# Retiming the last sequences' routing and row scatters around the start of the expert phase

A Trainium2 kernel in raw Bass, reviewed for correctness before it was run.

## The reference

~~~python
import numpy as np
import jax
import jax.numpy as jnp
def _softmax(x, axis=-1):
    return jax.nn.softmax(x, axis=axis)
def _gelu(x):
    return jax.nn.gelu(x, approximate=True)
def _silu(x):
    return jax.nn.silu(x)
def _sigmoid(x):
    return jax.nn.sigmoid(x)
def _layernorm(x, axis=-1, eps=1e-05):
    m = jnp.mean(x, axis=axis, keepdims=True)
    v = jnp.var(x, axis=axis, keepdims=True)
    return (x - m) / jnp.sqrt(v + eps)
def _scatter_add(tgt, idx, src, axis=0):
    return tgt.at[idx].add(src)
def _segment_sum(src, seg, n):
    return jax.ops.segment_sum(src, seg, n)
kernel_name = 'mk_seq_postln_d1_jaxref_r8_889007'
def setup_inputs(seed: int=0):
    np.random.seed(seed)
    _w = jnp.asarray
    def _L0_attn_setup():
        import jax, jax.numpy as jnp
        import numpy as np
        D_MODEL = 128
        N_HEADS = 16
        LAMBDA = 0.5
        EPS = 1e-09
        key = jax.random.key(seed)
        ks = jax.random.split(key, 5)
        B, L, D = (2, 256, D_MODEL)
        scale = 1.0 / np.sqrt(D)
        return {'x': jax.random.normal(ks[0], (B, L, D), dtype=jnp.float32), 'Wq': jax.random.normal(ks[1], (D, D), dtype=jnp.float32) * scale, 'bq': jnp.zeros((D,), dtype=jnp.float32), 'Wk': jax.random.normal(ks[2], (D, D), dtype=jnp.float32) * scale, 'bk': jnp.zeros((D,), dtype=jnp.float32), 'Wv': jax.random.normal(ks[3], (D, D), dtype=jnp.float32) * scale, 'bv': jnp.zeros((D,), dtype=jnp.float32), 'Wo': jax.random.normal(ks[4], (D, D), dtype=jnp.float32) * scale, 'bo': jnp.zeros((D,), dtype=jnp.float32)}
    _L0_attn_in = _L0_attn_setup()
    def _L0_ffn_setup():
        import jax, jax.numpy as jnp
        import numpy as np
        JITTER_EPS = 0.01
        def phi_routing(logits, jitter_eps=JITTER_EPS):
            m, sel = jax.lax.top_k(logits, 2)
            T, E = logits.shape
            m1 = m[:, :1]
            factor1 = jnp.maximum(jnp.abs(logits), m1)
            mask1 = (m1 - logits) / factor1 > 2.0 * jitter_eps
            p1 = jax.nn.softmax(jnp.where(mask1, -jnp.inf, logits), axis=-1)
            mult1 = jnp.take_along_axis(p1, sel[:, :1], axis=-1)
            m2 = m[:, 1:2]
            factor2 = jnp.maximum(jnp.abs(logits), m2)
            mask2 = (m2 - logits) / factor2 > 2.0 * jitter_eps
            drop_top1 = jnp.arange(E)[None, :] == sel[:, :1]
            p2 = jax.nn.softmax(jnp.where(mask2 | drop_top1, -jnp.inf, logits), axis=-1)
            mult2 = jnp.take_along_axis(p2, sel[:, 1:2], axis=-1)
            return (jnp.concatenate([mult1, mult2], axis=-1), sel)
        key = jax.random.key(seed)
        k = jax.random.split(key, 5)
        B, S, H, F, E = (1, 64, 128, 512, 8)
        return {'hidden_states': jax.random.normal(k[0], (B, S, H), jnp.float32), 'gate_w': jax.random.normal(k[1], (E, H), jnp.float32) * 0.02, 'w1': jax.random.normal(k[2], (E, F, H), jnp.float32) * 0.02, 'w2': jax.random.normal(k[3], (E, H, F), jnp.float32) * 0.02, 'w3': jax.random.normal(k[4], (E, F, H), jnp.float32) * 0.02}
    _L0_ffn_in = _L0_ffn_setup()
    _d = {'L0_attn_x': _L0_attn_in['x'], 'L0_attn_Wq': _L0_attn_in['Wq'], 'L0_attn_bq': _L0_attn_in['bq'], 'L0_attn_Wk': _L0_attn_in['Wk'], 'L0_attn_bk': _L0_attn_in['bk'], 'L0_attn_Wv': _L0_attn_in['Wv'], 'L0_attn_bv': _L0_attn_in['bv'], 'L0_attn_Wo': _L0_attn_in['Wo'], 'L0_attn_bo': _L0_attn_in['bo'], 'L0_ffn_gate_w': _L0_ffn_in['gate_w'], 'L0_ffn_w1': _L0_ffn_in['w1'], 'L0_ffn_w2': _L0_ffn_in['w2'], 'L0_ffn_w3': _L0_ffn_in['w3']}
    _x0 = _d['L0_attn_x']
    _d['L0_attn_x'] = jax.random.normal(jax.random.fold_in(jax.random.key(seed), 1), (16, 512, 128), dtype=_x0.dtype)
    del _x0
    return _d
def reference(L0_attn_x, L0_attn_Wq, L0_attn_bq, L0_attn_Wk, L0_attn_bk, L0_attn_Wv, L0_attn_bv, L0_attn_Wo, L0_attn_bo, L0_ffn_gate_w, L0_ffn_w1, L0_ffn_w2, L0_ffn_w3):
    def _L0_attn_ref(x, Wq, bq, Wk, bk, Wv, bv, Wo, bo):
        import jax, jax.numpy as jnp
        import numpy as np
        D_MODEL = 128
        N_HEADS = 16
        LAMBDA = 0.5
        EPS = 1e-09
        B, L, D = x.shape
        H = N_HEADS
        dk = D // H
        def heads(y):
            return y.reshape(B, L, H, dk).transpose(0, 2, 1, 3)
        Q = heads(x @ Wq.T + bq)
        K = heads(x @ Wk.T + bk)
        V = heads(x @ Wv.T + bv)
        scores = jnp.einsum('bhqd,bhkd->bhqk', Q, K) / jnp.sqrt(jnp.float32(dk))
        probs = jax.nn.softmax(scores, axis=-1)
        intervened = probs.at[:, :, :, 0].set(0.0)
        denom = jnp.clip(intervened.sum(axis=-1, keepdims=True), 1e-09, None)
        intervened = intervened / denom
        combined = probs + LAMBDA * (intervened - probs)
        attn_out = jnp.einsum('bhqk,bhkd->bhqd', combined, V)
        attn_out = attn_out.transpose(0, 2, 1, 3).reshape(B, L, D)
        return attn_out @ Wo.T + bo
    def _L0_ffn_ref(hidden_states, gate_w, w1, w2, w3):
        import jax, jax.numpy as jnp
        import numpy as np
        JITTER_EPS = 0.01
        def phi_routing(logits, jitter_eps=JITTER_EPS):
            m, sel = jax.lax.top_k(logits, 2)
            T, E = logits.shape
            m1 = m[:, :1]
            factor1 = jnp.maximum(jnp.abs(logits), m1)
            mask1 = (m1 - logits) / factor1 > 2.0 * jitter_eps
            p1 = jax.nn.softmax(jnp.where(mask1, -jnp.inf, logits), axis=-1)
            mult1 = jnp.take_along_axis(p1, sel[:, :1], axis=-1)
            m2 = m[:, 1:2]
            factor2 = jnp.maximum(jnp.abs(logits), m2)
            mask2 = (m2 - logits) / factor2 > 2.0 * jitter_eps
            drop_top1 = jnp.arange(E)[None, :] == sel[:, :1]
            p2 = jax.nn.softmax(jnp.where(mask2 | drop_top1, -jnp.inf, logits), axis=-1)
            mult2 = jnp.take_along_axis(p2, sel[:, 1:2], axis=-1)
            return (jnp.concatenate([mult1, mult2], axis=-1), sel)
        B, S, H = hidden_states.shape
        E = w1.shape[0]
        x = hidden_states.reshape(-1, H)
        logits = x @ gate_w.T
        routing_weights, selected = phi_routing(logits)
        T = x.shape[0]
        wte = jnp.zeros((T, E), x.dtype).at[jnp.arange(T)[:, None], selected].add(routing_weights)
        out = jnp.zeros_like(x)
        for e in range(E):
            h = jax.nn.silu(x @ w1[e].T) * (x @ w3[e].T)
            out = out + wte[:, e:e + 1] * (h @ w2[e].T)
        return out.reshape(B, S, H)
    x = L0_attn_x
    x = _layernorm(x + _L0_attn_ref(x, L0_attn_Wq, L0_attn_bq, L0_attn_Wk, L0_attn_bk, L0_attn_Wv, L0_attn_bv, L0_attn_Wo, L0_attn_bo), axis=-1)
    x = _layernorm(x + _L0_ffn_ref(x, L0_ffn_gate_w, L0_ffn_w1, L0_ffn_w2, L0_ffn_w3), axis=-1)
    return x
_drawn_inputs = setup_inputs
def setup_inputs(seed=0):
    import zlib
    import numpy as np
    out = dict(_drawn_inputs(seed))
    spreads = {'L0_attn_bq': (0.0, 0.756),
     'L0_attn_bk': (0.0, 0.8),
     'L0_attn_bv': (0.0, 0.1),
     'L0_attn_bo': (0.0, 0.1)}
    factors = {'L0_ffn_gate_w': 3.968, 'L0_ffn_w1': 3.481, 'L0_ffn_w2': 3.463, 'L0_ffn_w3': 3.464}
    for name, (base, spread) in spreads.items():
        noise = np.random.default_rng([zlib.crc32(name.encode()), seed]).standard_normal(out[name].shape)
        drawn = base * np.exp(spread * noise) if base else spread * noise
        out[name] = jnp.asarray(drawn.astype(out[name].dtype))
    for name, factor in factors.items():
        out[name] = (out[name] * factor).astype(out[name].dtype)
    return out
~~~

## The kernel before

This version passed the check below.

Parts that the change does not touch are left out, as marked.

~~~python
from contextlib import ExitStack
import numpy as np
import concourse.bass as bass
from concourse import mybir
P = 128
NB, L, D = 16, 512, 128
NH = 16
DK = D // NH
NT = NB * L
QC = L // P
HG = 4
NG = NH // HG
VW = 32
PARTS = 3
KR = PARTS * PARTS * DK
MR = 2
E, F = 8, 512
FC = F // P
HALVES = 2
TK = HALVES * P
REGION = NT + TK
FULL = 2 * NT // TK - (E - 1)
TILES = FULL + (2 * NT - FULL * TK) // P + E - 1
ROUTED = NB - 3
FIRST = 2 * ROUTED * L // TK - (E - 1)
ROW = 132
SKIP = 1 << 20
EPS = 1e-5
JITTER2 = 0.02
SCALE = float(1.0 / np.sqrt(np.float32(DK)))
BIG = 3.0e38
def layer(nc, xT, x, wqT, wkT, wvT, woT, bq, bk, bv, bo, gateT, w1T, w3T, w2T, out):
    f32, bf16, i32 = mybir.dt.float32, mybir.dt.bfloat16, mybir.dt.int32
    ALU, ACT, AXX = mybir.AluOpType, mybir.ActivationFunctionType, mybir.AxisListType.X
    parts_d = nc.dram_tensor("parts_d", [2, 2, PARTS, DK, NH * L], bf16).ap()
    x1_d = nc.dram_tensor("x1_d", [NT, D], f32).ap()
    y_d = nc.dram_tensor("y_d", [NT, D], f32).ap()
    rows_d = nc.dram_tensor("rows_d", [E * REGION + E * TK, ROW], f32).ap()
# ... lines 39 to 43 left out
    with ctx:
        def sb(name, shape, dt=f32):
            return ctx.enter_context(nc.sbuf_tensor(name + "_sb", shape, dt))
        def sem(name):
            return ctx.enter_context(nc.semaphore(name))
        regions = [sb(f"region{n}", [P, E * F]) for n in range(4)]
        QS = [regions[n][:, :].bitcast(bf16).rearrange("p (h q) -> p h q", h=NH) for n in (0, 1)]
        KS = [regions[n][:, :].bitcast(bf16).rearrange("p (h q) -> p h q", h=NH) for n in (2, 3)]
        W1, W3, W2 = regions[0], regions[2], regions[1]
        pt_flat = [sb(f"probs{n}", [P, HG * QC * L]) for n in range(2)]
        PT = [t[:, :].rearrange("p (j c q) -> p j c q", j=HG, c=QC) for t in pt_flat]
# ... lines 55 to 66 left out
        VE = [sb(f"values{n}", [P, QC, NH, VW]) for n in range(2)]
# ... lines 68 to 71 left out
        TN = sb("TN", [P, NG, L // VW, VW])
# ... lines 73 to 83 left out
        LL = sb("logits", [P, 2, QC, E])
# ... lines 85 to 89 left out
        H = sb("H", [P, 2, QC, E])
# ... lines 91 to 102 left out
        XE = [sb(f"sent{n}", [P, QC, 2, ROW]) for n in range(2)]
# ... lines 104 to 115 left out
        def psum(name, banks):
            return ctx.enter_context(nc.psum_tensor(name, [P, banks, L], f32))
# ... lines 118 to 122 left out
        RING, YRING = 6, 3
        values_flat = VE[0][:, :, :, :].rearrange("p c h v -> p (c h v)")
        XG = [values_flat[:, n * HALVES * ROW:(n + 1) * HALVES * ROW].rearrange("p (w r) -> p w r", w=HALVES)
              for n in range(RING)]
        parts_flat = [t[:, :, :].rearrange("p t q -> p (t q)").bitcast(f32) for t in qk_parts]
        XGT = [parts_flat[1][:, n * TK:(n + 1) * TK] for n in range(2)]
        at = 0
        SG = [carve(0, at + n * FC * TK, FC * TK).rearrange("p (c q) -> p c q", c=FC) for n in range(2)]
        at += 2 * FC * TK
        HH = [carve(0, at + n * FC * TK, FC * TK).rearrange("p (c q) -> p c q", c=FC) for n in range(2)]
        at += 2 * FC * TK
        YO = [carve(0, at + n * TK, TK).rearrange("p (w d) -> p w d", w=HALVES) for n in range(YRING)]
# ... lines 135 to 140 left out
        FRING = 5
# ... lines 142 to 165 left out
        s_rt, s_expd, s_offs = sem("route_step"), sem("expd_done"), sem("offsets_step")
        s_sent_step, s_scattered = sem("sent_x"), sem("scattered")
        s_tab, s_tab_done = sem("table_step"), sem("table_done")
        s_ends, s_pad = sem("expert_ends"), sem("padding_stored")
# ... lines 170 to 180 left out
        UNITS, STEPS = NB * NG, 2 * QC
        PERIODS = range(-3 * NG, NB * NG)
# ... lines 183 to 186 left out
        BEHIND = {(0, 5): ("px", -2), (1, 3): ("v", 1), (2, 2): ("wo", -1),
                  (3, 1): ("q", 3), (3, 4): ("xt", -1), (3, 5): ("k", 3), (3, 6): ("gl", -1)}
        ROUTE = {(0, 1): 0, (0, 2): 1, (0, 3): 2, (0, 4): 3, (1, 1): 4, (1, 6): 5}
        ring_at, ring_count = {}, 0
        for p in PERIODS:
            for k in range(STEPS):
                if is_unit(p):
                    ring_at["st", p, 2 * k] = ring_count
                    ring_at["st", p, 2 * k + 1] = ring_count + 1
                    ring_count += 2
                if k == 1 and is_unit(p + 1):
                    ring_at["mT", p + 1] = ring_count
                    ring_count += 1
# ... lines 200 to 204 left out
        TAIL_RING = {(1, 1): ("px", NB - 2), (3, 0): ("wo", NB - 1), (5, 1): ("xt", NB - 1),
                     (6, 0): ("gl", NB - 1), (8, 1): ("px", NB - 1)}
        TAIL = ring_count
# ... lines 208 to 218 left out
        def halves(t):
            return HALVES if t < FULL else 1
        def rows_in(t):
            return s_xg[t % RING], 16 * (t // RING + 1)
        def rows_out(t):
# ... lines 224 to 226 left out
        SPARE, SENT = 16, 16 * 2 * QC
        NORM, LN, RT, SENT_STEPS, OFFS = 6, 2 * QC, 20, 4, QC + 1
        block = ctx.enter_context(nc.Block())
        @block.sync
        def _(sp):
# ... lines 232 to 254 left out
                sp.dma_start(parts_d[b % 2, which].rearrange("t d (h q) -> (d h) t q", q=L),
                             qk_parts[which][:, :, :]).then_inc(s_parts_stored[which], 16)
            def load_qk(u):
                b, g = divmod(u, NG)
                if g == 0:
                    sp.wait_ge(s_parts_stored[0], 16 * (b + 1))
                    sp.wait_ge(s_parts_stored[1], 16 * (b + 1))
                if is_unit(u - 2 * NG):
                    sp.wait_ge(s_ring_ready, ring_at["st", u - 2 * NG, 15] + 1)
                else:
                    sp.wait_ge(s_ones, b % 2 + 1)
                heads = slice(HG * g * L, HG * (g + 1) * L)
                stored_q, stored_k = (parts_d[b % 2, which][:, :, heads] for which in range(2))
                s_loaded = qk_loaded(u)[0]
                for a in range(PARTS):
                    rows = slice(PARTS * DK * a, PARTS * DK * (a + 1))
                    sp.dma_start(QS[b % 2][rows, HG * g:HG * (g + 1), :],
                                 stored_q[a].unsqueeze(1).to_broadcast([DK, PARTS, HG * L])).then_inc(s_loaded, 16)
                    sp.dma_start(KS[b % 2][rows, HG * g:HG * (g + 1), :],
                                 stored_k.rearrange("t d q -> d t q")).then_inc(s_loaded, 16)
            def move_negmax(u):
                b, g = divmod(u, NG)
                sp.wait_ge(s_m_split, u + 1)
                for t in range(MR):
                    sp.dma_start(QS[b % 2][KR + t:KR + t + 1, HG * g:HG * (g + 1), :]
                                 .rearrange("o h (c q) -> o (h c) q", c=QC),
                                 negmax_parts[u % 2][:, t, :]).then_inc(s_m_loaded[u % 2], 16)
            def zero_y(b):
                sp.dma_start(y_b[b], padrow[:, 0:D].unsqueeze(1).to_broadcast([P, QC, D])).then_inc(s_zeroed, 16)
            def store_x1(b):
                sp.wait_ge(s_xn, b + 1)
                sp.dma_start(x1_b[b], xn[:, :, :]).then_inc(s_x1_stored, 16)
            def load_weights(u, s_loaded, *weights):
                sp.wait_ge(s_ring_ready, ring_at["st", u, 15] + 1)
                words = slice(E * F // NG * (u % NG), E * F // NG * (u % NG + 1))
                for dst, src in weights:
                    sp.dma_start(dst[:, words], src[:, words]).then_inc(s_loaded, 16)
            for p in PERIODS:
                b, g = divmod(p, NG)
                if is_unit(p + 1):
                    move_negmax(p + 1)
                if g == 0 and is_seq(b - 1):
                    load_x(b - 1)
                if g == 1 and is_seq(b + 2):
                    store_parts(b + 2, 0)
                if g == 2:
                    if is_seq(b + 2):
                        store_parts(b + 2, 1)
                    if 0 < b + 3 < NB:
                        load_xT(b + 3)
                if is_unit(p + 6):
                    load_qk(p + 6)
                if g == 3:
                    if is_seq(b - 1):
                        store_x1(b - 1)
                        if b == 1:
                            sp.wait_ge(s_const, 1)
                        zero_y(b - 1)
                if UNITS - 2 * NG < p <= UNITS - NG:
                    load_weights(p - 1, s_w13, (W1, w1T), (W3, w3T))
                elif p > UNITS - NG:
                    load_weights(p - 1, s_w2, (W2, w2T))
            def pad_ends():
                sp.wait_ge(s_ends, 1)
                for e in range(E):
                    end = sp.value_load(end_i[0:1, e:e + 1], min_val=0, max_val=E * REGION - TK)
                    sp.dma_start(rows_d[bass.ds(end, TK), :].rearrange("(w p) r -> p w r", w=HALVES),
                                 padrow[:, :].unsqueeze(1).to_broadcast([P, HALVES, ROW])).then_inc(s_pad, 16)
            load_x(NB - 1)
            sp.wait_ge(s_scattered, SPARE + SENT * ROUTED)
            sp.wait_ge(s_tab_done, 1)
            sp.wait_ge(s_pv_ready, UNITS - NG)
            for t in range(TILES):
                if t == RING:
                    load_weights(UNITS - 1, s_w2, (W2, w2T))
                elif t == RING + 5:
                    store_x1(NB - 1)
                    zero_y(NB - 1)
                elif t == RING + 16:
                    pad_ends()
                elif t == FIRST:
                    sp.wait_ge(s_scattered, SPARE + SENT * NB)
                    sp.wait_ge(s_pad, 16 * E)
                    sp.wait_ge(s_tab_done, 3)
                if t >= RING:
                    sp.wait_ge(*rows_out(t - RING))
                row = sp.value_load(row0_i[0:1, t:t + 1], min_val=0, max_val=E * REGION + (E - 1) * TK)
                sp.dma_start(XG[t % RING][:, 0:halves(t), :], rows_d[bass.ds(row, P * halves(t)), :]
                             .rearrange("(w p) r -> p w r", p=P)).then_inc(s_xg[t % RING], 16)
            for t in range(TILES - YRING, TILES):
                sp.wait_ge(*rows_out(t))
            sp.wait_ge(s_pv_ready, UNITS)
            def final_load(b):
                if b >= FRING:
                    sp.wait_ge(s_f_sum, b - FRING + 1)
                sp.dma_start(X1[b % FRING], x1_f[b]).then_inc(s_f_in[b % FRING], 16)
                sp.dma_start(Y0[b % FRING], y_f[b]).then_inc(s_f_in[b % FRING], 16)
            def final_store(b):
                sp.wait_ge(s_f_norm, b + 1)
                sp.dma_start(out_f[b], RES[b % FRING]).then_inc(s_f_stored[b % FRING], 16)
            for b in range(FRING):
                final_load(b)
            for b in range(NB):
                if b + FRING < NB:
                    final_load(b + FRING)
                final_store(b)
            for b in range(NB - FRING, NB):
                sp.wait_ge(s_f_stored[b % FRING], 16 * (b // FRING + 1))
        @block.tensor
        def _(pe):
            def ring_bank(*what):
                n = ring_at[what]
                if n >= 3:
                    pe.wait_ge(s_ring_done, n - 2 if n < TAIL else n)
                return bank_of(n)
            def maxima(u, k):
                b, g = divmod(u, NG)
                n = STEPS * u + k
                if n >= 2:
                    pe.wait_ge(s_mx_done, n - 1)
                if k == 0:
                    pe.wait_ge(*qk_loaded(u))
                h = HG * g + k // 2
                for i in range(2):
                    c = 2 * (k % 2) + i
                    last = nc.tensor.matmul(mx_ps[n % 2][:, i, :], QS[b % 2][0:KR, h, P * c:P * (c + 1)],
                                            KS[b % 2][0:KR, h, :], start=True, stop=True)
                last.then_inc(s_mx_ready, 1)
            def scores(u, i):
                b, g = divmod(u, NG)
                h, c = HG * g + i // QC, i % QC
                bank = ring_bank("st", u, i)
                if i == 0:
                    pe.wait_ge(s_m_loaded[u % 2], 16 * MR * (u // 2 + 1))
                nc.tensor.matmul(bank, KS[b % 2][0:KR + MR, h, P * c:P * (c + 1)],
                                 QS[b % 2][0:KR + MR, h, :], start=True, stop=True).then_inc(s_ring_ready, 1)
            def values(u, c):
                b, g = divmod(u, NG)
                if c == 0:
# ... lines 394 to 444 left out
            for p in PERIODS:
                b, g = divmod(p, NG)
                for k in range(STEPS):
# ... lines 448 to 451 left out
                    if is_unit(p):
                        scores(p, 2 * k + 1)
                    if is_unit(p - 1) and k % 2 == 1:
                        values(p - 1, k // 2)
                    if k == 1 and is_unit(p + 1):
                        negmax_to_rows(p + 1)
                    if (g, k) in BEHIND:
# ... lines 459 to 461 left out
            def tile_in(t):
                pe.wait_ge(*rows_in(t))
                for w in range(halves(t)):
                    last = nc.tensor.transpose(xgt_ps[:, TK * (t % 2) + P * w:TK * (t % 2) + P * (w + 1)],
# ... lines 466 to 531 left out
        def _(act):
# ... lines 533 to 536 left out
            def exp_chunk(u, i):
                if i == 0 and u >= 2:
                    act.wait_ge(s_pv_ready, u - 1)
                nc.scalar.activation(PT[u % 2][:, i // QC, i % QC, :], ring_bank("st", u, i),
# ... lines 541 to 581 left out
            for p in PERIODS:
                b, g = divmod(p, NG)
                for k in range(STEPS):
                    if is_unit(p):
                        exp_chunk(p, 2 * k)
                        exp_chunk(p, 2 * k + 1)
                    if k == 1 and is_unit(p + 1):
                        negmax_rows(p + 1)
                    if (g, k) in BEHIND:
                        name, off = BEHIND[g, k]
                        if is_seq(b + off):
                            behind(name, b + off)
                    if (g, k) == (0, 4) and is_seq(b - 2):
                        routing_exp(b - 2)
            def copy_weights(t):
# ... lines 597 to 638 left out
        def _(dve):
            V = nc.vector
# ... lines 641 to 665 left out
            def maxima(u, k):
                n = STEPS * u + k
                if k == 0 and u >= 2:
                    dve.wait_ge(s_ring_ready, ring_at["mT", u - 2] + 1)
                dve.wait_ge(s_mx_ready, n + 1)
                V.tensor_reduce(rowmax[u % 2][:, 2 * k:2 * k + 2], mx_ps[n % 2][:, :, :], axis=AXX, op=ALU.max,
                                negate=True).then_inc(s_mx_done, 1)
            def sums_by_query(u):
                b, g = divmod(u, NG)
                if g == 0 and b > 0:
                    dve.wait_ge(s_norm, NORM * b)
                dve.wait_ge(s_pv_ready, u + 1)
                V.transpose(TN[:, g, :, :].rearrange("p c v -> p (c v)"), acc_ps[:, 0, :]).then_inc(s_acc_drained, 1)
            SUMS = TN[:, :, :, :].rearrange("p g c v -> p (g c) v")
# ... lines 680 to 715 left out
            def per_choice(x):
                return x.unsqueeze(1).to_broadcast([P, 2, QC, E])
            def route(rb, part):
                par = rb % 2
                def rt(n):
# ... lines 721 to 756 left out
                elif part == 4:
# ... lines 758 to 764 left out
                    if is_seq(rb - 2):
                        dve.wait_ge(s_scattered, SPARE + SENT * (rb - 1))
                    V.reciprocal(XE[par][:, :, :, D + 1].rearrange("p c s -> p s c"), wsum[:, :, :])\
                     .then_inc(s_rt, 1)
# ... lines 769 to 815 left out
                                          op0=ALU.mult, op1=ALU.add))
                tb(V.tensor_copy(row0_i[:, which], row0[:, which]))
                tb(V.tensor_scalar(woff[:, which], expert[:, which], float(E - 1), float(F), ALU.min, ALU.mult))
                V.tensor_copy(woff_i[:, which], woff[:, which]).then_inc(s_tab_done, 1)
            def take(n):
                tb(V.tensor_scalar(upto, cum, float(n), None, ALU.min))
                tb(V.tensor_tensor(upto[:, 1:E], upto[:, 1:E], cum[:, 0:E - 1], ALU.subtract))
                tb(V.tensor_scalar(upto, upto, 0.0, None, ALU.max))
                tb(V.tensor_tensor(taken, taken, upto, ALU.add))
            def first_tables():
                dve.wait_ge(s_parts_stored[0], 16 * NB)
                dve.wait_ge(s_offs, OFFS * ROUTED + 1)
                tb(V.memset(padded[:, :, :], 0.0))
                tb(V.memset(taken, 0.0))
                tb(V.memset(start, 0.0))
                tb(V.tensor_tensor(cnt, offs[0:1, 0, :], eoff[0:1, :], ALU.subtract))
                whole_tiles(cnt, TK)
                running_sum()
                tile_places(0, FIRST)
                tile_rows(0, FIRST, TK)
                take(FIRST)
            def full_by_expert():
                tb(V.tensor_tensor(cnt, offs[0:1, QC, :], eoff[0:1, :], ALU.subtract))
                whole_tiles(cnt, TK)
                tb(V.tensor_tensor(tiles, tiles, taken, ALU.subtract))
                tb(V.tensor_copy(start, taken))
                running_sum()
            def rest_by_expert():
                tb(V.tensor_scalar_add(cnt, cnt, float(P - 1)))
                whole_tiles(cnt, P)
                tb(V.tensor_scalar(start, taken, float(HALVES), None, ALU.mult))
                tb(V.tensor_tensor(tiles, tiles, start, ALU.subtract))
                running_sum()
            for p in PERIODS:
                b, g = divmod(p, NG)
                for k in range(STEPS):
                    if k == 0 and is_unit(p - 2):
                        sums_by_query(p - 2)
                    if is_unit(p + 2):
                        maxima(p + 2, k)
                    if is_seq(b - 1):
                        if (g, k) == (1, 2):
                            reciprocals(b - 1)
                        elif (g, k) == (1, 7):
                            attn_to_rows(b - 1)
                        elif (g, k) == (2, 5):
                            ln_stats(b - 1)
                        elif (g, k) == (2, 6):
                            ln_moments(b - 1)
                        elif (g, k) == (3, 1):
                            ln_apply(b - 1)
                    if is_seq(b - 2):
                        if (g, k) in ROUTE:
                            route(b - 2, ROUTE[g, k])
                    if (p, k) == (UNITS - 2, 2):
                        first_tables()
            def tail(t):
                if t == 0:
                    sums_by_query(UNITS - 2)
                    route(NB - 2, 0)
                    route(NB - 2, 1)
                elif t == 1:
                    sums_by_query(UNITS - 1)
                    reciprocals(NB - 1)
                    route(NB - 2, 2)
                    route(NB - 2, 3)
                elif t == 2:
                    route(NB - 2, 4)
                    attn_to_rows(NB - 1)
                elif t == 3:
                    route(NB - 2, 5)
                elif t == 4:
                    ln_stats(NB - 1)
                    ln_moments(NB - 1)
                elif t == 5:
                    ln_apply(NB - 1)
                elif t in (7, 8):
                    route(NB - 1, 2 * (t - 7))
                    route(NB - 1, 2 * (t - 7) + 1)
                elif t in (9, 10):
                    route(NB - 1, t - 5)
                elif t == 11:
                    V.tensor_copy(end_i[:, :], offs[0:1, QC, :]).then_inc(s_ends, 1)
                elif t == 13:
                    full_by_expert()
                elif t == 15:
                    tile_places(FIRST, FULL)
                elif t == 17:
                    tile_rows(FIRST, FULL, TK)
                elif t == 19:
                    take(FULL - FIRST)
                elif t == 21:
                    rest_by_expert()
                elif t == 23:
                    tile_places(FULL, TILES)
                elif t == 25:
                    tile_rows(FULL, TILES, P)
            for t in range(TILES + 1):
                tail(t)
                if is_tile(t - 1):
                    dve.wait_ge(s_y_ready, t)
                    if t - 1 >= YRING:
                        dve.wait_ge(*rows_out(t - 1 - YRING))
                    for w in range(halves(t - 1)):
                        at = TK * ((t - 1) % 2) + D * w
                        last = V.tensor_scalar(YO[(t - 1) % YRING][:, w, :], y_ps[:, at:at + D],
                                               XG[(t - 1) % RING][:, w, D + 1:D + 2], None, ALU.mult)
                    last.then_inc(s_y, 1)
                if is_tile(t):
                    dve.wait_ge(s_silu, t + 1)
                    dve.wait_ge(s_lin, t + 1)
                    n = P * halves(t)
                    V.tensor_tensor(HH[t % 2][:, :, 0:n], lin_ps[:, :, 0:n], SG[t % 2][:, :, 0:n], ALU.mult)\
                     .then_inc(s_h, 1)
            for b in range(NB):
                dve.wait_ge(s_f_sum, b + 1)
                if b >= 2:
                    dve.wait_ge(s_f_step, 2 * QC * (b - 1))
                for c in range(QC):
                    V.bn_stats(f_stats[:, b % 2, c, :], sum_ps[b % 4][:, P * c:P * (c + 1)]).then_inc(s_f_step, 1)
                if b >= 2:
                    dve.wait_ge(s_f_rstd, 4 * (b - 1))
                for c in range(QC):
                    dve.wait_ge(s_f_step, 2 * QC * b + c + 1)
                    V.bn_aggr(f_meanvar[:, b % 2, c, :], f_stats[:, b % 2, c, :]).then_inc(s_f_step, 1)
        @block.gpsimd
        def _(pool):
            G = nc.gpsimd
            step_of = [0]
            def cst(ins):
                step_of[0] += 1
                ins.then_inc(s_pool_const, 1)
                pool.wait_ge(s_pool_const, step_of[0])
            cst(G.memset(ones[:, :], 1.0))
            cst(G.affine_select(out=ident[:, :], in_=ones[:, :], compare_op=ALU.is_equal, fill=0.0, base=0,
                                pattern=[[-1, P]], channel_multiplier=1))
            cst(G.affine_select(out=upper[:, :], in_=ones[:, :], compare_op=ALU.is_gt, fill=0.0, base=0,
                                pattern=[[1, P]], channel_multiplier=-1))
            cst(G.memset(minushalf[:, :], -0.5))
            cst(G.iota(rev[:, :, :], pattern=[[0, QC], [-1, E]], base=E, channel_multiplier=0,
                       allow_small_or_imprecise_dtypes=True))
            cst(G.iota(eoff[:, :], pattern=[[REGION // 64, E]], base=0, channel_multiplier=0,
                       allow_small_or_imprecise_dtypes=True))
            cst(G.tensor_scalar(eoff[:, :], eoff[:, :], 64.0, None, ALU.mult))
            cst(G.iota(partition[:, :], pattern=[[0, 1]], base=0, channel_multiplier=1,
                       allow_small_or_imprecise_dtypes=True))
            cst(G.tensor_scalar(notkey0[:, :], partition[:, :], 0.0, None, ALU.is_gt))
            cst(G.iota(dest[:, :, :], pattern=[[0, 2], [P, QC]], base=0, channel_multiplier=1,
                       allow_small_or_imprecise_dtypes=True))
            cst(G.iota(tab[:, 0, :], pattern=[[1, TILES]], base=0, channel_multiplier=0,
                       allow_small_or_imprecise_dtypes=True))
            cst(G.memset(padrow[:, :], 0.0))
            cst(G.memset(padrow[:, D:D + 1].bitcast(i32), SKIP))
            G.memset(rank[:, :], 0.0).then_inc(s_const, 1)
            def split_negmax(u):
                pool.wait_ge(s_ring_done, ring_at["mT", u] + 1)
                if u >= 2:
                    pool.wait_ge(s_m_loaded[u % 2], 16 * MR * (u // 2))
                G.tensor_copy(negmax_parts[u % 2][:, 0, :], negmax[u % 2][:, :]).then_inc(s_m_split_step, 1)
                pool.wait_ge(s_m_split_step, u + 1)
                G.tensor_tensor(negmax_parts[u % 2][:, 1, :], negmax[u % 2][:, :], negmax_parts[u % 2][:, 0, :],
                                ALU.subtract).then_inc(s_m_split, 1)
            def split_qk(b, which):
                n = split_no(b, which)
                exact, parts = full[which], qk_parts[which]
# ... lines 981 to 1002 left out
            def normalise(b):
                SUMS = TN[:, :, :, :].rearrange("p g c v -> p (g c) v")
# ... lines 1005 to 1026 left out
                    pool.wait_ge(s_xn, b)
                G.tensor_tensor(ysum[:, :, :], attn_out[:, :, :], x_sb[:, :, :], ALU.add).then_inc(s_ysum, 1)
            def inverse_deviation(b):
                pool.wait_ge(s_ln, LN * (b + 1))
                if b > 0:
                    pool.wait_ge(s_xn, b)
                G.tensor_scalar(rstd[:, :], meanvar[:, :, 1], EPS, None, ALU.add).then_inc(s_rstd, 1)
                pool.wait_ge(s_rstd, 2 * b + 1)
                G.tensor_tensor(rstd[:, :], rstd[:, :], minushalf[:, :], ALU.pow).then_inc(s_rstd, 1)
            def send_x(b):
                pool.wait_ge(s_xn, b + 1)
                if b >= 2:
                    pool.wait_ge(s_scattered, SPARE + SENT * (b - 1))
                for s in range(2):
                    G.tensor_copy(XE[b % 2][:, :, s, 0:D], xn[:, :, :]).then_inc(s_sent_step, 1)
                G.tensor_copy(XE[b % 2][:, :, :, D].bitcast(i32).rearrange("p c s -> p s c"), dest[:, :, :])\
                 .then_inc(s_sent_step, 1)
                pool.wait_ge(s_sent_step, SENT_STEPS * b + 3)
                G.tensor_scalar(dest[:, :, :], dest[:, :, :], float(L), None, ALU.add).then_inc(s_sent_step, 1)
            def count_rows(b):
                pool.wait_ge(s_ring_done, ring_at["px", b] + 1)
                if b > 0:
                    pool.wait_ge(s_rt, RT * (b - 1) + 18)
                if b == ROUTED + 1:
                    pool.wait_ge(s_tab_done, 1)
                if b > 0:
                    pool.wait_ge(s_offs, OFFS * b)
                G.tensor_copy(offs[:, 0, :], offs[:, QC, :] if b > 0 else eoff[:, :]).then_inc(s_offs, 1)
                for c in range(QC):
                    pool.wait_ge(s_offs, OFFS * b + 1 + c)
                    G.tensor_tensor(offs[:, c + 1, :], offs[:, c, :], prefix[:, 1, c, :], ALU.add).then_inc(s_offs, 1)
            def scatter(b, s, chunks=range(QC)):
                pool.wait_ge(s_rt, RT * (b + 1))
                pool.wait_ge(s_sent_step, SENT_STEPS * (b + 1))
                for c in chunks:
                    G.indirect_dma_start(rows_d, bass.IndirectOffsetOnAxis(ap=pos[b % 2][:, s, c:c + 1], axis=0),
                                         XE[b % 2][:, c, s, :], None).then_inc(s_scattered, 16)
            r = E * REGION
            G.dma_start(rows_d[r:r + E * TK, :].rearrange("(e p) w -> p e w", p=P),
                        padrow[:, :].unsqueeze(1).to_broadcast([P, E * HALVES, ROW])).then_inc(s_scattered, 16)
            for p in PERIODS:
                b, g = divmod(p, NG)
                if g == 3 and is_seq(b - 1):
                    inverse_deviation(b - 1)
                if is_unit(p + 1):
                    split_negmax(p + 1)
                if g == 0:
                    if is_seq(b - 3):
                        scatter(b - 3, 0)
                    if is_seq(b - 2):
                        pool.wait_ge(s_rt, RT * (b - 2) + 14)
                    if is_seq(b - 1):
                        add_bo(b - 1)
                    if is_seq(b + 2):
                        split_qk(b + 2, 0)
                if g == 1:
                    if is_seq(b - 1):
                        normalise(b - 1)
                    if is_seq(b - 2):
                        count_rows(b - 2)
                    if is_seq(b - 3):
                        scatter(b - 3, 1)
                    if is_seq(b + 2) and b + 2 > 0:
                        split_qk(b + 2, 1)
                if g == 2:
                    if is_seq(b - 1):
                        residual(b - 1)
                    if is_seq(b + 1):
                        values_without_key0(b + 1)
                if g == 3:
                    if is_seq(b - 1):
                        send_x(b - 1)
            def tail(t):
                b = NB - 1
                if t == 0:
                    pool.wait_ge(*rows_in(0))
                    for s in range(2):
                        scatter(b - 2, s)
                    add_bo(b)
                elif t == 1:
                    normalise(b)
                elif t == 2:
                    count_rows(b - 1)
                elif t == 3:
                    residual(b)
                elif t == 4:
                    inverse_deviation(b)
                elif t == 5:
                    send_x(b)
                elif t in (6, 7, 8, 9):
                    if t == 9:
                        count_rows(b)
                    scatter(b - 1, (t - 6) // 2, range(t % 2 * 2, t % 2 * 2 + 2))
                elif t in (11, 12, 13, 14):
                    scatter(b, (t - 11) // 2, range((t - 11) % 2 * 2, (t - 11) % 2 * 2 + 2))
            for t in range(TILES):
                tail(t)
                pool.wait_ge(s_y, t + 1)
                if t < 2:
                    pool.wait_ge((s_x1_stored, s_zeroed)[t], 16 * (NB - 1))
                else:
                    if t in (FIRST, FIRST + 1):
                        pool.wait_ge((s_x1_stored, s_zeroed)[t % 2], 16 * NB)
                    pool.wait_ge(*rows_out(t - 2))
                for w in range(halves(t)):
                    G.indirect_dma_start((x1_d, y_d)[t % 2], bass.IndirectOffsetOnAxis(
                        ap=XG[t % RING][:, w, D:D + 1].bitcast(i32), axis=0), YO[t % YRING][:, w, :], None,
                        bounds_check=NT - 1, oob_is_err=False, compute_op=ALU.add).then_inc(s_y_out[t % YRING], 16)
            for b in range(NB):
                n = b % 2
                pool.wait_ge(s_f_step, 2 * QC * (b + 1))
                if b >= 2:
                    pool.wait_ge(s_f_norm, b - 1)
                G.tensor_scalar(f_vareps[:, n, :], f_meanvar[:, n, :, 1], EPS, None, ALU.add).then_inc(s_f_rstd, 1)
                G.tensor_scalar(f_negmean[:, n, :], f_meanvar[:, n, :, 0], -1.0, None, ALU.mult).then_inc(s_f_rstd, 1)
                pool.wait_ge(s_f_rstd, 4 * b + 1)
                G.tensor_tensor(f_rstd[:, n, :], f_vareps[:, n, :], minushalf[:, :], ALU.pow).then_inc(s_f_rstd, 1)
                pool.wait_ge(s_f_rstd, 4 * b + 3)
                G.tensor_tensor(f_shift[:, n, :], f_negmean[:, n, :], f_rstd[:, n, :], ALU.mult).then_inc(s_f_rstd, 1)
_SHAPES = {
    "xT": (D, NT), "x": (NT, D), "wqT": (D, D), "wkT": (D, D), "wvT": (D, D), "woT": (D, D),
    "bq": (D, 1), "bk": (D, 1), "bv": (1, D), "bo": (1, D), "gateT": (D, E),
    "w1T": (D, E * F), "w3T": (D, E * F), "w2T": (P, E * F),
}
def kernel(**inputs):
    import concourse.bacc as bacc
    from concourse.bass_utils import run_bass_kernel_spmd
    a = {k.removeprefix("L0_"): np.asarray(v) for k, v in inputs.items()}
    tokens = a["attn_x"].reshape(NT, D)
    def by_element(t):
        return t.reshape(NH, DK, -1).swapaxes(0, 1).reshape(t.shape)
    w2 = a["ffn_w2"].reshape(E, D, FC, P)
    arrays = {
        "xT": tokens.T, "x": tokens,
        "wqT": by_element(a["attn_Wq"]).T, "wkT": by_element(a["attn_Wk"]).T, "wvT": a["attn_Wv"].T, "woT": a["attn_Wo"].T,
        "bq": by_element(a["attn_bq"]).reshape(D, 1), "bk": by_element(a["attn_bk"]).reshape(D, 1),
        "bv": a["attn_bv"].reshape(1, D), "bo": a["attn_bo"].reshape(1, D),
        "gateT": a["ffn_gate_w"].T,
        "w1T": a["ffn_w1"].transpose(2, 0, 1).reshape(D, E * F),
        "w3T": a["ffn_w3"].transpose(2, 0, 1).reshape(D, E * F),
        "w2T": w2.transpose(3, 0, 2, 1).reshape(P, E * F),
    }
    arrays = {k: np.ascontiguousarray(v) for k, v in arrays.items()}
    nc = bacc.Bacc("TRN2", target_bir_lowering=False, num_devices=1)
    args = [nc.dram_tensor(k, list(_SHAPES[k]), mybir.dt.float32, kind="ExternalInput").ap() for k in _SHAPES]
    out = nc.dram_tensor("out", [NT, D], mybir.dt.float32, kind="ExternalOutput").ap()
    layer(nc, *args, out)
    r = run_bass_kernel_spmd(nc, [arrays], core_ids=[0])
    return r.results[0]["out"].reshape(NB, L, D)
~~~

## The change

The change moves the row scatter of sequence 13 out of the expert phase's first tile and into the last two attention periods on GpSimd, so the first tile no longer carries eight indirect DMAs. The sync queue waits for fourteen scattered sequences instead of thirteen before it loads the first expert tile. The remaining routing of sequences 14 and 15, the table steps and the scatter of sequence 15 are spread over later tiles to even out the Vector and GpSimd work.

~~~diff
--- before.py
+++ after.py
@@ -320,9 +320,9 @@
                     end = sp.value_load(end_i[0:1, e:e + 1], min_val=0, max_val=E * REGION - TK)
                     sp.dma_start(rows_d[bass.ds(end, TK), :].rearrange("(w p) r -> p w r", w=HALVES),
                                  padrow[:, :].unsqueeze(1).to_broadcast([P, HALVES, ROW])).then_inc(s_pad, 16)
             load_x(NB - 1)
-            sp.wait_ge(s_scattered, SPARE + SENT * ROUTED)
+            sp.wait_ge(s_scattered, SPARE + SENT * (ROUTED + 1))
             sp.wait_ge(s_tab_done, 1)
             sp.wait_ge(s_pv_ready, UNITS - NG)
             for t in range(TILES):
                 if t == RING:
@@ -881,35 +881,36 @@
                     route(NB - 2, 3)
                 elif t == 2:
                     route(NB - 2, 4)
                     attn_to_rows(NB - 1)
-                elif t == 3:
-                    route(NB - 2, 5)
                 elif t == 4:
                     ln_stats(NB - 1)
                     ln_moments(NB - 1)
                 elif t == 5:
                     ln_apply(NB - 1)
+                    route(NB - 2, 5)
                 elif t in (7, 8):
                     route(NB - 1, 2 * (t - 7))
                     route(NB - 1, 2 * (t - 7) + 1)
-                elif t in (9, 10):
-                    route(NB - 1, t - 5)
-                elif t == 11:
+                elif t == 10:
+                    route(NB - 1, 4)
+                elif t == 12:
+                    route(NB - 1, 5)
+                elif t == 13:
                     V.tensor_copy(end_i[:, :], offs[0:1, QC, :]).then_inc(s_ends, 1)
-                elif t == 13:
+                elif t == 15:
                     full_by_expert()
-                elif t == 15:
+                elif t == 17:
                     tile_places(FIRST, FULL)
-                elif t == 17:
+                elif t == 19:
                     tile_rows(FIRST, FULL, TK)
-                elif t == 19:
+                elif t == 21:
                     take(FULL - FIRST)
-                elif t == 21:
+                elif t == 23:
                     rest_by_expert()
-                elif t == 23:
+                elif t == 25:
                     tile_places(FULL, TILES)
-                elif t == 25:
+                elif t == 27:
                     tile_rows(FULL, TILES, P)
             for t in range(TILES + 1):
                 tail(t)
                 if is_tile(t - 1):
@@ -1092,17 +1093,16 @@
                     if is_seq(b - 1):
                         residual(b - 1)
                     if is_seq(b + 1):
                         values_without_key0(b + 1)
+                if g >= 2 and b == NB - 1:
+                    scatter(b - 2, g - 2)
                 if g == 3:
                     if is_seq(b - 1):
                         send_x(b - 1)
             def tail(t):
                 b = NB - 1
                 if t == 0:
-                    pool.wait_ge(*rows_in(0))
-                    for s in range(2):
-                        scatter(b - 2, s)
                     add_bo(b)
                 elif t == 1:
                     normalise(b)
                 elif t == 2:
@@ -1116,10 +1116,10 @@
                 elif t in (6, 7, 8, 9):
                     if t == 9:
                         count_rows(b)
                     scatter(b - 1, (t - 6) // 2, range(t % 2 * 2, t % 2 * 2 + 2))
-                elif t in (11, 12, 13, 14):
-                    scatter(b, (t - 11) // 2, range((t - 11) % 2 * 2, (t - 11) % 2 * 2 + 2))
+                elif t in (13, 14, 15, 16):
+                    scatter(b, (t - 13) // 2, range((t - 13) % 2 * 2, (t - 13) % 2 * 2 + 2))
             for t in range(TILES):
                 tail(t)
                 pool.wait_ge(s_y, t + 1)
                 if t < 2:
~~~

## The check

The check is the build for the chip, then a run in the instruction-level simulator with its race detector on. The run must end, and the outputs must be finite and agree with the reference within bounds. The ways it can end:

A. it passes
B. a data race: two accesses to the same memory (SBUF, PSUM or DRAM) that nothing orders, a PSUM bank conflict among them
C. a semaphore race: a wait that different increments can meet, or an increment or clear that is not ordered with a wait and can change what the wait sees
D. deadlock or hang: instructions wait on each other for ever, whether the build finds the cycle, the simulator stops, or the run times out
E. NaN or inf turns up in an output or on the way
F. wrong values: finite, but they differ from the reference by more than the check allows
G. a read of memory that was never written or still holds another tile's data, or an access out of bounds
H. the build refuses the kernel: no space, an operand or instruction that the hardware rules do not allow, or a check of the builder such as low-precision accumulation
I. the chip stops the program with an error

## The review, before the run

The numbers used are NB = 16, NG = 4, UNITS = 64, ROUTED = 13, FIRST = 45, FULL = 57, TILES = 78, SPARE = 16 and SENT = 128. `s_scattered` therefore stands at 16 + 128·n once n whole sequences have landed.

**`s_scattered` around periods 60 to 63 (least trust).** In the steady state the Pool queue issues `scatter(b - 3, 0)` at g = 0 and `scatter(b - 3, 1)` at g = 1. At g = 3, `send_x(b - 1)` waits for `SPARE + SENT * (b - 2)`. Pool thus confirms everything it has issued before it issues the next sequence's scatter. Each threshold can then be met by one set of increments only.

The new lines break that rhythm at b = 15:
- p = 60 and 61 issue sequence 12, which is eight DMAs from `XE[0]`.
- p = 62 issues `scatter(13, 0)`.
- p = 63 issues `scatter(13, 1)`, placed before `send_x(14)`.
- `send_x(14)` then waits for 16 + 128·13 = 1680.

The last confirmed value on Pool is 1552, from `send_x(13)`, by the waits written in the code. DVE's `route(13, 4)` also waits for only 1552. Counting only the waits written in the code: Sixteen DMAs worth 256 counts are therefore outstanding, and the wait asks for 128 of them.

`scatter(13, 0)` waits on `s_rt` ≥ 280 and `s_sent_step` ≥ 56. Neither follows from completion of sequence 12's DMAs. No other visible line waits for 1680 before that point.

Increments of sequence 13 can thus stand in for those of sequence 12. The wait guards `XE[0]`, which `send_x(14)` overwrites while sequence 12 may still be read from it. The Trainium skill's DMA page says completion is not FIFO per issuing engine, and that two DMAs in flight on one semaphore can pass a threshold early. In simulated time sequence 12 has probably landed, but a detector that works from ordering has no edge to rely on.

The rest of the kernel avoids this pattern. It uses rings such as `s_xg[t % RING]`, `s_y_out[t % YRING]` and `s_m_loaded[u % 2]`.

**Other waits on `s_scattered`.**
- sp now waits for 1808, everything issued by then. `scatter(14)` starts at Pool tile 6, after tile 0 has been loaded, so this is safe.
- DVE `route(14, 4)` at t = 2 waits for 1680. It runs after tile 0's HH, which follows sp's wait for 1808, so it is safe.
- `send_x(15)` and `route(15, 4)` wait for 1808, already established, so they are safe.
- sp at FIRST waits for 2064, the full total, so it is safe.

**Deadlock.** `scatter(13, 0)` at p = 62 needs `route(13, 5)` from DVE (1, 6) at p = 61. The count for sequence 13 is issued by Pool at p = 61, before that scatter. sp's larger wait needs nothing that sp issues later. In the expert phase Pool `tail(t)` follows DVE `tail(t)`:
- `route(14, 5)` at 5 precedes `scatter(14)` at 6.
- `route(15, 5)` at 12 precedes `scatter(15)` at 13.
- `count_rows(15)` at Pool 9 needs `s_rt` ≥ 298, reached at DVE 5.

No cycle appears.

**Tables.** `s_ends` at DVE 13 precedes `pad_ends` at sp tile 22. The last `tile_rows` at DVE 27 precedes sp's `s_tab_done` ≥ 3 at tile 45. The first tables still count thirteen sequences from `offs[0:1, 0, :]`, so tiles 0 to 44 do not read sequence 13's rows.

**Reordered DVE work.** `ln_apply(15)` now runs before `route(14, 5)`. It publishes `xn`, while part 5 is the position work for sequence 14. `px` for sequence 15 is at (8, 1), after tile 5. Shared scratch is possible in the omitted lines but unlikely.

**Dropped `rows_in(0)` wait.** Of what is left in `tail(0)`, only `add_bo(15)` now runs without it. Everything later on Pool follows `s_y`.

**Shapes, numerics, build.** No operand, shape, dtype or allocation changes.

The remaining doubt is whether the detector treats DMAs of one Pool queue as completing in order.

Chances: A 0.26, B 0.08, C 0.58, D 0.03, E 0.01, F 0.02, G 0.01, H 0.01, I 0.00.

Forecast: C

## The result

The version failed with a semaphore race.

~~~text
SemaphoreRace: Pool (I-21832) waits for semaphore $147 scattered >= 1680, which can be met by Pool (I-21747) (incremented it to 1616), Pool (I-21778) (incremented it to 1632), Pool (I-21781) (incremented it to 1648), Pool (I-21784) (incremented it to 1664), Pool (I-21787) (incremented it to 1680) and also by Pool (I-21810) (incremented it to 1744), Pool (I-21820) (incremented it to 1760), Pool (I-21823) (incremented it to 1776), Pool (I-21826) (incremented it to 1792), Pool (I-21829) (incremented it to 1808): on hardware the wait may pass after either.
~~~

## The repair

A later version passed the same check. Against the failing version:

~~~diff
--- before.py
+++ after.py
@@ -1088,23 +1088,24 @@
                     if is_seq(b - 3):
                         scatter(b - 3, 1)
                     if is_seq(b + 2) and b + 2 > 0:
                         split_qk(b + 2, 1)
                 if g == 2:
                     if is_seq(b - 1):
                         residual(b - 1)
                     if is_seq(b + 1):
                         values_without_key0(b + 1)
-                if g >= 2 and b == NB - 1:
-                    scatter(b - 2, g - 2)
                 if g == 3:
                     if is_seq(b - 1):
                         send_x(b - 1)
+                    if b == NB - 1:
+                        for s in range(2):
+                            scatter(b - 2, s)
             def tail(t):
                 b = NB - 1
                 if t == 0:
                     add_bo(b)
                 elif t == 1:
                     normalise(b)
                 elif t == 2:
                     count_rows(b - 1)
                 elif t == 3:
~~~

## Which parts matter

Each of these was run through the same check:

- only the part of the repair at lines 1097 to 1098 (from `if g >= 2 and b == NB - 1:`) of the failing version: deadlocked ("DeadlockException: Deadlock detected! / simulate(): machine quiescent with 10 timeline(s) still parked — deadlock: /   core 0 I-1039: parked on SemWait { wait: SyncWait { sync_type: semaphore, id: 147, ant_name: Some("scattered"), wait_mode: sem_ge_imm, wait_value: Some(1808), wait_reg: None }, receive_overhead_ns: 0 }")
- only the part of the repair at lines 1102 to 1102 (from `def tail(t):`) of the failing version: failed with a semaphore race, as before

## Why

The fault is the pair of lines added to GpSimd's period loop, `if g >= 2 and b == NB - 1:` and `scatter(b - 2, g - 2)`, which run before `send_x(b - 1)` in the same loop body. For b = 15 they issue `scatter(13, 0)` at period 62 and `scatter(13, 1)` at period 63. Only after both does `send_x(14)` run.

Each scatter half is four indirect DMAs of 16 counts, so a sequence adds 128 to `s_scattered`, on top of the 16 from the padding store. The values on Pool are these:
- `send_x(13)` at period 59 waits for 16 + 128·12 = 1552.
- `scatter(12, 0)` and `scatter(12, 1)` at periods 60 and 61 take the count to 1616 and then 1680.
- `scatter(13, 0)` and `scatter(13, 1)` take it to 1744 and then 1808.
- `send_x(14)` executes `pool.wait_ge(s_scattered, SPARE + SENT * (b - 1))`, which is 1680.

All of these but 1552 appear in the message. It says that the Pool wait for 1680 can be met by increments to 1616 through 1680 and also by increments to 1744 through 1808. In the printed code only `send_x(14)` makes a Pool wait for 1680.

When that wait begins, DMAs of sequences 12 and 13 may be in flight, and increments of either can satisfy it. Nothing in the printed Pool code confirms 1680 before sequence 13 is issued. The waits inside `scatter` are on `s_rt` and `s_sent_step`, and neither follows from sequence 12's DMAs completing.

The wait protects `XE[b % 2]`. `send_x(14)` overwrites `XE[0]`, which sequence 12's DMAs read.

The steady state has no such ambiguity. `scatter(b - 3, ...)` at g = 0 and 1 is confirmed by `send_x(b - 1)` at g = 3 before the next sequence is scattered.

The repair deletes the early pair and puts both halves of `scatter(13)` after `send_x(14)` at period 63. Pool then passes 1680 when sequence 12 is the only source of the missing counts. Sequence 13's increments come later in program order. The next Pool wait, 1808 in `send_x(15)` at tile 5, comes before `scatter(14, ...)` at tile 6. This cures the race rather than hiding it from the checker.

The partial runs separate the two hunks. With only the insertion, the early scatters remain and the run failed with a semaphore race, as before. The deletion is therefore needed to remove the race.

With only the deletion, sequence 13 is never scattered and the count stops at 16 + 13·128 = 1680. In code order, sp's `sp.wait_ge(s_scattered, SPARE + SENT * (ROUTED + 1))`, for 1808, stands before its first tile load. Pool's next increments are `scatter(14, ...)` in `tail(6)`, behind `pool.wait_ge(s_y, t + 1)` for tile 0. sp waits for Pool, and Pool waits, through Vector, for the tile that sp has not loaded. The message prints the 1808 wait without an engine. The other two waits for 1808, in `send_x(15)` and `route(15, 4)`, lie behind tile 0, so the parked one is sp's. The insertion is needed because nothing else then scatters sequence 13, whose rows the experts read.

The raised sp wait, the retimed Vector tail, the dropped `pool.wait_ge(*rows_in(0))` and the shifted scatters of sequence 15 all stand in the passing version. None of them by itself brings the fault.

The evidence does not settle why each group in the message starts at the fourth DMA of a first half. Moving only `scatter(13, 1)` behind `send_x(14)` was not run. By the counts it would still leave more in flight than the wait needs. An explicit Pool wait for 1680 ahead of `scatter(13, 0)` was also not run.

## On a chip

It could do harm. The Trainium skill's page "DMA: Bandwidth & Descriptors" says that two DMAs in flight on one semaphore can let a wait pass before the earlier one has landed. One engine with seven of its eight sequence 12 shares done is covered by another engine with nine done, and `send_x(14)` could then overwrite `XE[0]` rows not yet sent. The two periods between issue and overwrite make this unlikely, but no chip run is shown.

## The review in hindsight

The forecast was right and named the mechanism exactly. The deciding step was listing Pool's issues and confirmations together for periods 60 to 63: "The last confirmed value on Pool is 1552", followed by "Sixteen DMAs worth 256 counts are therefore outstanding, and the wait asks for 128 of them."

It then checked that the waits at the head of `scatter`, `s_rt` ≥ 280 and `s_sent_step` ≥ 56, do not follow from sequence 12's completion. Together with "No other visible line waits for 1680 before that point", that closed the visible ways out. The threshold 1680 and the line order, `scatter(13, 1)` before `send_x(14)`, agree with the tool message, which does not name the guarded buffer `XE[0]`.

The doubt it left open, whether DMAs of one Pool queue count as completing in order, was settled by the run as far as sequences 12 and 13 go: the tool does not assume it between them. Its remark on possible shared scratch between `ln_apply(15)` and `route(14, 5)` is answered as well, because the passing version keeps that order.

## What to carry to other kernels

When DMAs are moved earlier and share one counting semaphore, list every issue and every wait on that semaphore in program order, for the issuing engine and for each other engine that waits on it. A threshold does not prove that a batch has completed if increments of a later batch, not counted in the threshold, can arrive before all of the counted ones have. Moving an issue past an existing wait can break this even when all the totals still match. Deleting the early issue without reissuing it later starves the waits that count it.
